# A change to a kernel

A Trainium2 kernel in Tile for eight cores. Each change is traced through the code before it is run; then its result is given, and at the end why.

## The inputs

From the reference program:

~~~python
kernel_name = 'mk_recurrent_d1_jaxref_r4_306570'
~~~

The reference program's inputs, by name, type and shape, before any split over the cores:

~~~text
L0_attn_x: bfloat16 [8, 2048, 256]
L0_attn_Wqkv: bfloat16 [256, 768]
L0_attn_bqkv: bfloat16 [768]
L0_attn_Wg: bfloat16 [256, 682]
L0_attn_bg: bfloat16 [682]
L0_attn_Wu: bfloat16 [256, 682]
L0_attn_bu: bfloat16 [682]
L0_attn_Wd: bfloat16 [682, 256]
L0_attn_bd: bfloat16 [256]
L0_attn_g1: bfloat16 [256]
L0_attn_b1: bfloat16 [256]
L0_attn_g2: bfloat16 [256]
L0_attn_b2: bfloat16 [256]
L0_ffn_weight: bfloat16 [256, 256]
~~~

## The kernel

This version passes the check below.

~~~python
import concourse.bass as bass
import concourse.tile as tile
from concourse import mybir
from concourse.libnrt import (
    PhysicalAddress,
    get_dma_mask_from_physical,
    logical_to_physical_core_id,
)
from concourse.masks import make_identity
BF = mybir.dt.bfloat16
F32 = mybir.dt.float32
ACT = mybir.ActivationFunctionType
ALU = mybir.AluOpType
D = 256
H = 682
NT = 16
HT = 6
HR = 42
JORD = (0, 1, 2, 3, 5, 4)
LN_EPS = 1e-5
ATTN_EPS = 1e-6
GRP = [(0,), (1, 2), (3, 4), (5,), (6,), (7,)]
CHUNKS = [(2 * p, 2) for p in range(7)] + [(14, 1), (15, 1)]
PE, ACTE, DVE, POOL = "PE", "ACT", "DVE", "POOL"
SLOTS = {
    "A": 2, "B": 4, "F": 2, "nk": 3, "ek": 3, "kp": 4, "nq": 2, "eq": 3, "y": 16,
    "hat": 8, "sg": 4, "u": 3, "x1T": 2, "sq": 2, "hT": 2, "small": 1000,
}
class Plan:
    def __init__(self):
        self.ops = []
        self.writers = {}
        self.users = {}
        self.tags = {}
    def op(self, eng, dur, fn, reads=(), writes=(), alloc=None, bias=0.0, after=(), tag=None):
        i = len(self.ops)
        pred = set(after)
        for k in reads:
            pred.update(self.writers[k])
        for k in writes:
            self.writers.setdefault(k, []).append(i)
        for k in list(reads) + list(writes):
            if k in self.tags:
                self.users[k].append(i)
        if alloc:
            for k, t in alloc:
                self.tags[k] = t
                self.users[k] = [i]
        self.ops.append(
            dict(eng=eng, dur=dur, fn=fn, pred=pred, alloc=alloc or [], bias=bias, tag=tag)
        )
        return i
    def order(self):
        ops = self.ops
        n = len(ops)
        succ = [[] for _ in range(n)]
        for i, o in enumerate(ops):
            for p in o["pred"]:
                succ[p].append(i)
        lat = lambda a, b: (
            0.2 if ops[a]["eng"] != ops[b]["eng"] else (0.0 if ops[a]["eng"] == PE else 0.14)
        )
        bl = [0.0] * n
        for i in range(n - 1, -1, -1):
            bl[i] = ops[i]["dur"] + max([bl[j] + lat(i, j) for j in succ[i]], default=0.0)
        prio = [bl[i] + ops[i]["bias"] for i in range(n)]
        held = {}
        for k, us in self.users.items():
            for u in us:
                held.setdefault(u, []).append(k)
        left = {k: len(us) for k, us in self.users.items()}
        kend = {}
        free = {t: [0.0] * c for t, c in SLOTS.items()}
        fin = [None] * n
        npred = [len(o["pred"]) for o in ops]
        cand = {i for i in range(n) if npred[i] == 0}
        clock = {o["eng"]: 0.0 for o in ops}
        out = []
        while cand:
            best = {}
            for i in cand:
                o = ops[i]
                r = clock[o["eng"]]
                for p in o["pred"]:
                    r = max(r, fin[p] + lat(p, i))
                ok = True
                for _, t in o["alloc"]:
                    need = sum(1 for _, t2 in o["alloc"] if t2 == t)
                    if len(free[t]) < need:
                        ok = False
                        break
                    r = max(r, sorted(free[t])[need - 1])
                if ok:
                    best.setdefault(o["eng"], []).append((r, i))
            pick = None
            for e, lst in best.items():
                m = min(lst)[0]
                w = [(r, i) for r, i in lst if r <= m + 0.12]
                r, i = max(w, key=lambda x: (prio[x[1]], -x[1]))
                if pick is None or r < pick[0]:
                    pick = (r, i)
            assert pick is not None, "no free slot"
            r, i = pick
            o = ops[i]
            for _, t in o["alloc"]:
                free[t].remove(min(free[t]))
            fin[i] = r + o["dur"]
            clock[o["eng"]] = fin[i]
            cand.remove(i)
            out.append((r, i))
            for k in held.get(i, ()):
                kend[k] = max(kend.get(k, 0.0), fin[i])
                left[k] -= 1
                if left[k] == 0:
                    free[self.tags[k]].append(kend[k] + 0.1)
            for j in succ[i]:
                npred[j] -= 1
                if npred[j] == 0:
                    cand.add(j)
        assert len(out) == n
        out.sort()
        return out
def input_shard_spec():
    return {"L0_attn_x": (("core_a", "core_b", "hbm"), None, None)}
def kernel(tc, ins, outs):
    nc = tc.nc
    out = outs[0]
    x_d = ins["L0_attn_x"]
    xv = x_d.rearrange("b (p t) d -> p (b t) d", p=128)
    ov = out.rearrange("b (p t) d -> p b t d", p=128)
    with (
        tc.tile_pool(name="const", bufs=1) as cp,
        tc.tile_pool(name="big", bufs=1) as bp,
        tc.tile_pool(name="work", bufs=2) as wp,
        tc.tile_pool(name="small", bufs=4) as sp,
        tc.tile_pool(name="psum", bufs=1, space=bass.MemoryType.PSUM) as pp,
    ):
        X = [bp.tile([128, 4, D], BF, name=f"x{g}") for g in range(4)]
        rows_q = cp.tile([2, 128], BF, name="rows_q")
        rows = cp.tile([16, 128], BF, name="rows")
        kb = cp.tile([2, 2, D], BF, name="kb")
        wqkv = cp.tile([128, 2, 768], BF, name="wqkv")
        wt_raw = cp.tile([128, 2, D], BF, name="wt_raw")
        wr = cp.tile([128, 2, 128], BF, name="wr")
        wd = cp.tile([128, HT, D], BF, name="wd")
        wgu = [cp.tile([128, 2, 640], BF, name=f"wgu{i}") for i in range(2)]
        bqkv = ins["L0_attn_bqkv"]
        pos1 = cp.tile([128, 1], F32, name="pos1")
        warm = cp.tile([128, 1], F32, name="warm")
        nc.gpsimd.memset(pos1[:], 1.0)
        wz = cp.tile([128, 512], BF, name="wz")
        nc.vector.memset(wz[:], 0.0)
        nc.vector.memset(kb[:], 1.0)
        nc.vector.memset(rows[:], 0.0)
        nc.vector.memset(wr[:], 0.0)
        for h in range(2):
            nc.sync.dma_start(out=X[0][:, 2 * h : 2 * h + 2, :], in_=xv[:, 2 * h : 2 * h + 2, :])
        wqkv_d = ins["L0_attn_Wqkv"].rearrange("(k p) e -> p k e", p=128)
        nc.sync.dma_start(out=wqkv[:, :, 0:256], in_=wqkv_d[:, :, 0:256])
        nc.sync.dma_start(out=X[1][:], in_=xv[:, 4:8, :])
        nc.scalar.activation(warm[:], pos1[:], ACT.Exp)
        nc.scalar.dma_start(out=wqkv[:, :, 256:512], in_=wqkv_d[:, :, 256:512])
        nc.scalar.dma_start(
            out=kb[0:1, :, :],
            in_=bqkv[256:512].rearrange("(o r c) -> o r c", o=1, r=1).broadcast_to([1, 2, D]),
        )
        def row_load(tl, r, ap, n):
            k = n // 128
            nc.scalar.dma_start(
                out=tl[r : r + k, :], in_=ap[0 : k * 128].rearrange("(r c) -> r c", c=128)
            )
            if n % 128:
                nc.scalar.dma_start(
                    out=tl[r + k : r + k + 1, 0 : n % 128],
                    in_=ap[k * 128 : n].rearrange("(o c) -> o c", o=1),
                )
        row_load(rows_q, 0, bqkv, 256)
        nc.sync.dma_start(
            out=wt_raw[:], in_=ins["L0_ffn_weight"].rearrange("(k p) e -> p k e", p=128)
        )
        for g in range(2, 4):
            nc.sync.dma_start(out=X[g][:], in_=xv[:, 4 * g : 4 * g + 4, :])
        nc.sync.dma_start(out=wqkv[:, :, 512:768], in_=wqkv_d[:, :, 512:768])
        row_load(rows, 0, ins["L0_attn_bg"], H)
        row_load(rows, 6, ins["L0_attn_bu"], H)
        def bcast_load(name, ap):
            t = cp.tile([128, D], BF, name=name)
            nc.sync.dma_start(
                out=t[:],
                in_=ap.rearrange("(o c) -> o c", o=1).broadcast_to([128, D]),
            )
            return t
        def small_row(r, ap):
            nc.sync.dma_start(
                out=rows[r : r + 2, :], in_=ap.rearrange("(r c) -> r c", c=128)
            )
        small_row(12, ins["L0_attn_g1"])
        small_row(14, ins["L0_attn_b1"])
        bv_bc = bcast_load("bv_bc", bqkv[512:768])
        g2_bc = bcast_load("g2_bc", ins["L0_attn_g2"])
        b2_bc = bcast_load("b2_bc", ins["L0_attn_b2"])
        for i, nm in enumerate(("L0_attn_Wg", "L0_attn_Wu")):
            src = ins[nm].rearrange("(k p) h -> p k h", p=128)
            nc.sync.dma_start(out=wgu[i][:], in_=src[:, :, 0:640])
            nc.sync.dma_start(out=wr[:, :, 64 * i : 64 * i + HR], in_=src[:, :, 640:H])
        nc.sync.dma_start(
            out=wd[:, 0:5, :],
            in_=ins["L0_attn_Wd"][0:640, :].rearrange("(k p) e -> p k e", p=128),
        )
        nc.sync.dma_start(out=wd[0:HR, 5, :], in_=ins["L0_attn_Wd"][640:H, :])
        nc.sync.dma_start(
            out=wd[HR : HR + 1, 5, :], in_=ins["L0_attn_bd"].rearrange("(o c) -> o c", o=1)
        )
        pid = nc.sync.partition_id()
        ident = cp.tile([128, 128], BF, name="ident")
        ones2 = cp.tile([2, 128], BF, name="ones2")
        onesf = cp.tile([128, 128], F32, name="onesf")
        mhalf = cp.tile([128, 4], F32, name="mhalf")
        xn = [bp.tile([128, 4, 258], BF, name=f"xn{g}") for g in range(4)]
        xnT = [bp.tile([128, 2, 512], BF, name=f"xnT{g}") for g in range(4)]
        qpT = [bp.tile([128, 2, 512], BF, name=f"qpT{g}") for g in range(4)]
        gate = [bp.tile([128, 4, D], BF, name=f"gate{g}") for g in range(4)]
        gz = [bp.tile([128, 4, D], BF, name=f"gz{g}") for g in range(4)]
        res = [bp.tile([128, 4, D], BF, name=f"res{g}") for g in range(4)]
        mine = [bp.tile([128, n * D], BF, name=f"mine{i}") for i, (_, n) in enumerate(CHUNKS)]
        every = [
            bp.tile([128, 7, n * D], BF, name=f"every{i}") for i, (_, n) in enumerate(CHUNKS)
        ]
        hT = [bp.tile([128, HT, 512], BF, name=f"hT{i}") for i in range(2)]
        bq1 = cp.tile([128, 2], F32, name="bq1")
        nbq = cp.tile([128, 2], F32, name="nbq")
        cols = cp.tile([128, 16], F32, name="cols")
        wscale = cp.tile([128, 1], F32, name="wscale")
        wtern = cp.tile([128, 2, D], BF, name="wtern")
        wT = cp.tile([128, 2, D], BF, name="wT")
        kvs = cp.tile([128, 2, D + 1], BF, name="kvs")
        rden = cp.tile([128, 16], F32, name="rden")
        wsum = cp.tile([128, 1], F32, name="wsum")
        thr = cp.tile([128, 2], F32, name="thr")
        mm = cp.tile([128, 2, D], BF, name="mm")
        mT = cp.tile([128, 2, D], BF, name="mT")
        ks = cp.tile([128, 2], F32, name="ks")
        de = cp.tile([128, 16], F32, name="de")
        sums = [cp.tile([128, 8], F32, name=f"sums{g}") for g in range(len(GRP))]
        P = Plan()
        op = P.op
        W = {}
        def psum(key, shape, dt, tag):
            W[key] = pp.tile(shape, dt, name="ps_" + tag, tag=tag, bufs=SLOTS[tag])
            return W[key]
        def work(key, shape, dt, tag):
            W[key] = wp.tile(shape, dt, name=tag, tag=tag, bufs=SLOTS[tag])
            return W[key]
        def f():
            make_identity(nc, ident[:])
            nc.gpsimd.memset(mhalf[:], -0.5)
        op(POOL, 0.5, f, writes=["ident", "mhalf"], bias=500)
        def f():
            nc.vector.memset(ones2[:], 1.0)
            nc.vector.memset(onesf[:], 1.0)
            for g in range(4):
                nc.vector.memset(xn[g][:, :, D : D + 1], 1.0)
        op(DVE, 1.2, f, writes=["ones"], bias=500)
        def f():
            for i in range(2):
                nc.gpsimd.memset(hT[i][0:64, 5, :], 1.0)
        op(POOL, 1.0, f, writes=["hones"], bias=-300)
        def dma(key, t):
            P.ops.append(
                dict(eng="D" + str(key), dur=t, fn=None, pred=set(), alloc=[], bias=1000, tag=None)
            )
            P.writers[key] = [len(P.ops) - 1]
        dma(("X", 0, 0), 2.3)
        dma(("X", 0, 1), 2.8)
        dma("wqkv", 5.0)
        dma(("X", 1, 0), 5.0)
        dma(("X", 1, 1), 5.0)
        dma(("X", 2, 0), 8.0)
        dma(("X", 2, 1), 8.0)
        dma(("X", 3, 0), 9.0)
        dma(("X", 3, 1), 9.0)
        dma("wt_raw", 9.0)
        dma("rows_q", 5.0)
        dma("kb", 5.0)
        dma("rest", 20.0)
        def f():
            wup = psum("wup", [128, 512], F32, "A")
            for i in range(10):
                nc.tensor.matmul(wup[:], ident[:], wz[:], start=(i == 0), stop=(i == 9))
        op(PE, 4.2, f, reads=["ident"], alloc=[("wup", "A")], bias=500)
        def f():
            rq = psum("rq", [128, 512], BF, "A")
            nc.tensor.transpose(rq[:, 0:2], rows_q[:], ident[0:2, 0:2])
        op(PE, 0.06, f, reads=["rows_q", "ident"], writes=["rq"], alloc=[("rq", "A")], bias=60)
        def f():
            nc.vector.tensor_scalar(bq1[:], W["rq"][:, 0:2], 1.0, None, ALU.add)
            nc.vector.tensor_scalar(nbq[:], W["rq"][:, 0:2], -1.0, None, ALU.mult)
        op(DVE, 0.14, f, reads=["rq"], writes=["bq"], bias=60)
        def f():
            rp = psum("rp", [128, 512], BF, "A")
            nc.tensor.transpose(rp[:, 0:16], rows[:], ident[0:16, 0:16])
        op(PE, 0.06, f, reads=["rest", "ident"], writes=["rp"], alloc=[("rp", "A")])
        op(DVE, 0.08, lambda: nc.vector.tensor_copy(out=cols[:], in_=W["rp"][:, 0:16]),
           reads=["rp"], writes=["cols"])
        def f():
            wabs = wp.tile([128, 2 * D], F32, name="wabs", bufs=1)
            nc.scalar.activation(
                wabs[:], wt_raw[:].rearrange("p k e -> p (k e)"), ACT.Abs, accum_out=wsum[:]
            )
        op(ACTE, 0.62, f, reads=["wt_raw"], writes=["wsum"])
        def f():
            sps = psum("sps", [128, 512], F32, "A")
            nc.tensor.matmul(sps[:, 0:1], onesf[:], wsum[:], start=True, stop=True)
        op(PE, 0.25, f, reads=["wsum", "ones"], writes=["sps"], alloc=[("sps", "A")])
        def f():
            nc.vector.tensor_scalar(
                wscale[:], W["sps"][:, 0:1], 1.0 / 65536.0, 1e-5, ALU.mult, ALU.max
            )
            nc.vector.tensor_scalar(thr[:, 0:1], wscale[:], 0.5, None, ALU.mult)
            nc.vector.tensor_scalar(thr[:, 1:2], wscale[:], -0.5, None, ALU.mult)
        op(DVE, 0.4, f, reads=["sps"], writes=["thr"])
        def f():
            wlo = wp.tile([128, 2, D], BF, name="wlo", bufs=1)
            W["wlo"] = wlo
            nc.vector.tensor_scalar(wlo[:], wt_raw[:], thr[:, 1:2], None, ALU.is_lt)
        op(DVE, 0.26, f, reads=["thr"], writes=["wlo"])
        op(DVE, 0.66, lambda: nc.vector.scalar_tensor_tensor(
            wtern[:], wt_raw[:], thr[:, 0:1], W["wlo"][:], ALU.is_gt, ALU.subtract),
           reads=["wlo"], writes=["wtern"])
        def f():
            wps = psum("wps", [128, 2, 512], BF, "A")
            for i in range(2):
                for k in range(2):
                    nc.tensor.transpose(
                        wps[:, i, k * 128 : (k + 1) * 128],
                        wtern[:, k, i * 128 : (i + 1) * 128], ident[:],
                    )
        op(PE, 0.26, f, reads=["wtern", "ident"], writes=["wps"], alloc=[("wps", "A")])
        op(DVE, 0.6, lambda: nc.vector.tensor_copy(out=wT[:], in_=W["wps"][:, :, 0:D]),
           reads=["wps"], writes=["wT"])
        exps = []
        bq_ = [56, 50, 20, 15]
        projs = []
        def stats_ops(pre, srcs, tag, n, bias, rd):
            def f():
                mv = sp.tile([128, n, 2], F32, name="mv", tag=tag + "mv")
                W[pre, "mv"] = mv
                sts = []
                for src in srcs():
                    st = sp.tile([128, 6], F32, name="st", tag=tag + "st", bufs=8)
                    nc.vector.bn_stats(st[:], src)
                    sts.append(st)
                for i, st in enumerate(sts):
                    nc.vector.bn_aggr(mv[:, i, :], st[:])
                ve = sp.tile([128, n], F32, name="ve", tag=tag + "ve")
                W[pre, "ve"] = ve
                nc.vector.tensor_scalar(ve[:], mv[:, :, 1], LN_EPS, None, ALU.add)
            op(DVE, 0.335 * n + 0.08 * n + 0.3, f, reads=rd, writes=[(pre, "ve")], bias=bias)
            def f():
                rs = sp.tile([128, n], F32, name="rs", tag=tag + "rs")
                W[pre, "rs"] = rs
                nc.gpsimd.tensor_tensor(rs[:], W[pre, "ve"][:], mhalf[:, 0:n], ALU.pow)
            op(POOL, 0.35 + 0.16 * n, f, reads=[(pre, "ve"), "mhalf"], writes=[(pre, "rs")],
               bias=bias)
        def xn_op(g, h, t, eng, pre, b):
            def f():
                e = nc.vector if eng == DVE else nc.gpsimd
                e.tensor_scalar(
                    xn[g][:, t, 0:D], X[g][:, t, :], W[pre, "mv"][:, t - b, 0:1],
                    W[pre, "rs"][:, t - b : t - b + 1], ALU.subtract, ALU.mult,
                )
            op(eng, 0.26 if eng == DVE else 1.29, f, reads=[(pre, "rs"), "ones"],
               writes=[("xn", g, h)], bias=40 + (3 - g) * 6)
        acc = []
        def falloc():
            for i in range(2):
                acc.append(psum(f"acc{i}", [128, 512], F32, "F"))
        m_first = [True]
        m_count = [0]
        for g in range(4):
            b1 = 40 + (3 - g) * 6
            for h in range(2):
                pre = ("p1", g, h)
                stats_ops(
                    pre, lambda g=g, h=h: [X[g][:, 2 * h + j, :] for j in range(2)], "p1", 2,
                    b1, [("X", g, h)],
                )
                for t in (2 * h, 2 * h + 1):
                    eng = POOL if (g >= 2 or (g == 1 and h)) else DVE
                    xn_op(g, h, t, eng, pre, 2 * h)
            for h in range(2):
                def f(g=g, h=h):
                    tp = psum(("tp", g, h), [128, 2, 256], BF, "A")
                    for j in range(2):
                        for k in range(2):
                            nc.tensor.transpose(
                                tp[:, k, j * 128 : (j + 1) * 128],
                                xn[g][:, 2 * h + j, k * 128 : (k + 1) * 128], ident[:],
                            )
                op(PE, 0.27, f, reads=[("xn", g, h), "ident"], writes=[("tp", g, h)],
                   alloc=[(("tp", g, h), "A")], bias=b1)
                eng = DVE if h else ACTE
                def f(g=g, h=h, eng=eng):
                    c = nc.vector.tensor_copy if eng == DVE else nc.scalar.copy
                    c(out=xnT[g][:, :, 256 * h : 256 * h + 256], in_=W["tp", g, h][:])
                op(eng, 0.33 if eng == DVE else 0.48, f, reads=[("tp", g, h)],
                   writes=[("xnT", g, h)], bias=b1)
            for h in range(2):
                def f(g=g, h=h):
                    ps = psum(("kps", g, h), [128, 2, D], F32, "B")
                    nc.tensor.matmul(
                        ps[:].rearrange("p a b -> p (a b)"), ones2[:],
                        kb[:].rearrange("p a b -> p (a b)"), start=True, stop=False,
                        skip_group_check=True,
                    )
                    for j in range(2):
                        t = 2 * h + j
                        for k in range(2):
                            nc.tensor.matmul(
                                ps[:, j, :], xnT[g][:, k, t * 128 : (t + 1) * 128],
                                wqkv[:, k, 256:512], start=False, stop=(k == 1),
                                skip_group_check=True,
                            )
                i = op(PE, 0.79, f, reads=[("xnT", g, h), "wqkv", "kb", "ones"],
                   writes=[("kps", g, h)], alloc=[(("kps", g, h), "B")], bias=b1)
                projs.append(i)
                def f(g=g, h=h):
                    nk = work(("nk", g, h), [128, 2, D], F32, "nk")
                    nc.scalar.activation(
                        nk[:], W["kps", g, h][:], ACT.Relu, scale=-1.0, bias=pos1[:]
                    )
                op(ACTE, 0.57, f, reads=[("kps", g, h)], writes=[("nk", g, h)],
                   alloc=[(("nk", g, h), "nk")], bias=b1)
                def f(g=g, h=h):
                    ek = work(("ek", g, h), [128, 2, D], BF, "ek")
                    nc.scalar.activation(ek[:], W["nk", g, h][:], ACT.Exp, scale=-1.0)
                exps.append(op(ACTE, 0.52, f, reads=[("nk", g, h)], writes=[("ek", g, h)],
                               alloc=[(("ek", g, h), "ek")], bias=b1))
                def f(g=g, h=h):
                    kp = work(("kp", g, h), [128, 2, D], BF, "kp")
                    nc.vector.tensor_tensor(
                        kp[:], W["ek", g, h][:], W["kps", g, h][:], ALU.max
                    )
                op(DVE, 0.6, f, reads=[("ek", g, h), ("kps", g, h)], writes=[("kp", g, h)],
                   alloc=[(("kp", g, h), "kp")], bias=b1)
                def f(g=g, h=h):
                    if not acc:
                        falloc()
                    for j in range(2):
                        t = 2 * h + j
                        for i in range(2):
                            nc.tensor.matmul(
                                acc[i][:, 0 : D + 1],
                                W["kp", g, h][:, j, i * 128 : (i + 1) * 128],
                                xn[g][:, t, 0 : D + 1],
                                start=(g == 0 and t == 0), stop=(g == 3 and t == 3),
                                skip_group_check=True,
                            )
                first = g == 0 and h == 0
                op(PE, 0.53, f, reads=[("kp", g, h), ("xn", g, h)] + ([] if first else ["acc"]),
                   writes=["acc"], alloc=[("acc0", "F"), ("acc1", "F")] if first else None,
                   bias=b1)
                if not first:
                    for k in ("acc0", "acc1"):
                        P.users[k].append(len(P.ops) - 1)
            for i in range(2):
                def f(g=g, i=i):
                    qs = psum(("qs", g, i), [128, 512], F32, "B")
                    for k in range(2):
                        nc.tensor.matmul(
                            qs[:], wqkv[:, k, i * 128 : (i + 1) * 128], xnT[g][:, k, :],
                            start=(k == 0), stop=(k == 1),
                        )
                op(PE, 0.525, f, reads=[("xnT", g, 0), ("xnT", g, 1), "wqkv"],
                   writes=[("qs", g, i)], alloc=[(("qs", g, i), "B")], bias=bq_[g])
                projs.append(len(P.ops) - 1)
                def f(g=g, i=i):
                    nq = work(("nq", g, i), [128, 512], F32, "nq")
                    nc.scalar.activation(
                        nq[:], W["qs", g, i][:], ACT.Relu, scale=-1.0, bias=nbq[:, i : i + 1]
                    )
                op(ACTE, 0.57, f, reads=[("qs", g, i), "bq"], writes=[("nq", g, i)],
                   alloc=[(("nq", g, i), "nq")], bias=bq_[g])
                def f(g=g, i=i):
                    eq = work(("eq", g, i), [128, 512], BF, "eq")
                    nc.scalar.activation(eq[:], W["nq", g, i][:], ACT.Exp, scale=-1.0)
                exps.append(op(ACTE, 0.52, f, reads=[("nq", g, i)], writes=[("eq", g, i)],
                               alloc=[(("eq", g, i), "eq")], bias=bq_[g]))
                def f(g=g, i=i):
                    nc.vector.scalar_tensor_tensor(
                        qpT[g][:, i, :], W["qs", g, i][:], bq1[:, i : i + 1],
                        W["eq", g, i][:], ALU.add, ALU.max,
                    )
                op(DVE, 0.66, f, reads=[("qs", g, i), ("eq", g, i)], writes=[("qpT", g)],
                   bias=bq_[g])
        def kvuse():
            for k in ("acc0", "acc1"):
                P.users[k].append(len(P.ops) - 1)
        op(DVE, 0.33, lambda: nc.vector.tensor_copy(out=mm[:, 0, :], in_=acc[0][:, 0:D]),
           reads=["acc"], writes=["mm"], bias=60)
        kvuse()
        op(ACTE, 0.27, lambda: nc.scalar.copy(out=mm[:, 1, :], in_=acc[1][:, 0:D]),
           reads=["acc"], writes=["mm"], bias=60)
        kvuse()
        def f():
            for i in range(2):
                nc.vector.tensor_copy(out=ks[:, i : i + 1], in_=acc[i][:, D : D + 1])
            nc.vector.tensor_copy(out=kvs[:, :, D], in_=ks[:])
        op(DVE, 0.4, f, reads=["acc"], writes=["ks"], bias=55)
        kvuse()
        def f():
            mps = psum("mps", [128, 2, 256], BF, "A")
            for i in range(2):
                for k in range(2):
                    nc.tensor.transpose(
                        mps[:, k, i * 128 : (i + 1) * 128],
                        mm[:, i, k * 128 : (k + 1) * 128], ident[:],
                    )
        op(PE, 0.26, f, reads=["mm", "ident"], writes=["mps"], alloc=[("mps", "A")], bias=60)
        op(DVE, 0.33, lambda: nc.vector.tensor_copy(out=mT[:], in_=W["mps"][:]),
           reads=["mps"], writes=["mT"], bias=60)
        def f():
            kvp = psum("kvp", [128, 2, D], F32, "F")
            for i in range(2):
                for k in range(2):
                    nc.tensor.matmul(
                        kvp[:, i, :], mT[:, k, i * 128 : (i + 1) * 128], wqkv[:, k, 512:768],
                        start=(k == 0), stop=(k == 1),
                    )
        op(PE, 0.525, f, reads=["mT"], writes=["kvp"], alloc=[("kvp", "F")], bias=60)
        for i in range(2):
            op(DVE, 0.4, lambda i=i: nc.vector.scalar_tensor_tensor(
                kvs[:, i, 0:D], bv_bc[:], ks[:, i : i + 1], W["kvp"][:, i, :],
                ALU.mult, ALU.add), reads=["kvp", "ks", "rest"], writes=["kvs"], bias=60)
        pend = {}
        t2op = {}
        last = len(GRP) - 1
        def sl2(p):
            return p // 2, slice(2 * (p % 2), 2 * (p % 2) + 2)
        def gate_ops(p, b2):
            g, sl = sl2(p)
            def f():
                gp = psum(("gp", p), [128, 2, D], F32, "B")
                for j in range(2):
                    t = 2 * (p % 2) + j
                    for k in range(2):
                        nc.tensor.matmul(
                            gp[:, j, :], xnT[g][:, k, t * 128 : (t + 1) * 128],
                            wT[:, k, :], start=(k == 0), stop=(k == 1),
                        )
            op(PE, 0.525, f, reads=["wT", ("xnT", g, p % 2)], writes=[("gp", p)],
               alloc=[(("gp", p), "B")], bias=b2, after=projs)
            op(ACTE, 0.57, lambda: nc.scalar.activation(
                gate[g][:, sl, :], W["gp", p][:], ACT.Silu, scale=wscale[:]),
               reads=[("gp", p), "thr"], writes=[("gate", p)], bias=b2, after=exps)
            op(POOL, 1.11, lambda: nc.gpsimd.tensor_tensor(
                res[g][:, sl, :], gate[g][:, sl, :],
                b2_bc[:].unsqueeze(1).broadcast_to([128, 2, D]), ALU.mult),
               reads=[("gate", p), "rest"], writes=[("res0", p)], bias=b2,
               after=[pend["pow0"]] if "pow0" in pend else [])
            op(POOL, 1.11, lambda: nc.gpsimd.tensor_tensor(
                res[g][:, sl, :], res[g][:, sl, :], X[g][:, sl, :], ALU.add),
               reads=[("res0", p)], writes=[("res", p)], bias=b2)
            op(DVE, 0.335, lambda: nc.vector.tensor_tensor(
                gz[g][:, sl, :], gate[g][:, sl, :],
                g2_bc[:].unsqueeze(1).broadcast_to([128, 2, D]), ALU.mult),
               reads=[("gate", p), "rest"], writes=[("gz", p)], bias=b2)
        def dn_ops(g4, bias, after):
            def f():
                dn = psum(("dn", g4), [128, 512], F32, "A")
                for t in range(4):
                    for k in range(2):
                        nc.tensor.matmul(
                            dn[:, t : t + 1], qpT[g4][:, k, t * 128 : (t + 1) * 128],
                            kvs[:, k, D : D + 1], start=(k == 0), stop=(k == 1),
                        )
            op(PE, 0.21, f, reads=["ks", ("qpT", g4)], writes=[("dn", g4), ("dnx", g4)],
               after=after, alloc=[(("dn", g4), "A")], bias=bias)
            def f():
                sl = slice(4 * g4, 4 * g4 + 4)
                nc.vector.tensor_scalar(
                    de[:, sl], W["dn", g4][:, 0:4], ATTN_EPS, None, ALU.add
                )
                nc.vector.reciprocal(rden[:, sl], de[:, sl])
            op(DVE, 0.27, f, reads=[("dn", g4)], writes=[("rden", g4)], bias=bias)
        def attn_ops(c, ba):
            n = 2 * len(GRP[c])
            for q, p in enumerate(GRP[c]):
                g, _ = sl2(p)
                aft = [t2op[c - 2]] if c > 1 else []
                if ("dn", g) not in P.writers:
                    dn_ops(g, ba + 0.5, aft)
                def f(p=p, g=g):
                    nm = psum(("nm", p), [128, 2, D], F32, "A")
                    for j in range(2):
                        t = 2 * (p % 2) + j
                        for k in range(2):
                            nc.tensor.matmul(
                                nm[:, j, :], qpT[g][:, k, t * 128 : (t + 1) * 128],
                                kvs[:, k, 0:D], start=(k == 0), stop=(k == 1),
                            )
                op(PE, 0.525, f, reads=["kvs", ("dnx", g), ("qpT", g)], writes=[("nm", p)],
                   alloc=[(("nm", p), "A")], bias=ba, after=aft)
                for j in range(2):
                    t = 2 * q + j
                    tt = 2 * p + j
                    def f(p=p, g=g, j=j, t=t, tt=tt):
                        y = work(("y", tt), [128, D], BF, "y")
                        nc.vector.scalar_tensor_tensor(
                            y[:], W["nm", p][:, j, :], rden[:, tt : tt + 1],
                            xn[g][:, tt % 4, 0:D], ALU.mult, ALU.add,
                            accum_out=sums[c][:, t : t + 1],
                        )
                    op(DVE, 0.46, f, reads=[("nm", p), ("rden", g)], writes=[("y", tt)],
                       alloc=[(("y", tt), "y")], bias=ba)
                    def f(t=t, tt=tt):
                        sq = work(("sq", tt), [128, D], BF, "sq")
                        nc.scalar.activation(
                            sq[:], W["y", tt][:], ACT.Square,
                            accum_out=sums[c][:, 4 + t : 5 + t],
                        )
                    op(ACTE, 0.4, f, reads=[("y", tt)], writes=[("ss", c)],
                       alloc=[(("sq", tt), "sq")], bias=ba)
            def f():
                m = sp.tile([128, 4], F32, name="m1")
                q = sp.tile([128, 4], F32, name="q1")
                v = sp.tile([128, 4], F32, name="v1")
                W["m1", c], W["v1", c] = m, v
                su, ss = sums[c][:, 0:n], sums[c][:, 4 : 4 + n]
                m, q, v = m[:, 0:n], q[:, 0:n], v[:, 0:n]
                nc.vector.tensor_scalar(m, su, 1.0 / D, None, ALU.mult)
                nc.vector.tensor_scalar(q, ss, 1.0 / D, LN_EPS, ALU.mult, ALU.add)
                nc.vector.tensor_tensor(v, m, m, ALU.mult)
                nc.vector.tensor_tensor(v, q, v, ALU.subtract)
                nc.vector.tensor_scalar(v, v, LN_EPS, None, ALU.max)
            op(DVE, 0.65, f, reads=[("ss", c)], writes=[("v1", c)], bias=ba)
            def f():
                rs = sp.tile([128, 4], F32, name="rs1")
                W["rs1", c] = rs
                nc.gpsimd.tensor_tensor(rs[:, 0:n], W["v1", c][:, 0:n], mhalf[:, 0:n], ALU.pow)
            i = op(POOL, 0.35 + 0.16 * n, f, reads=[("v1", c)], writes=[("rs1", c)], bias=ba)
            pend.setdefault("pow0", i)
            t0 = 2 * GRP[c][0]
            for t in range(n):
                def f(t=t, tt=t0 + t):
                    hat = work(("hat", tt), [128, D], BF, "hat")
                    nc.vector.tensor_scalar(
                        hat[:], W["y", tt][:], W["m1", c][:, t : t + 1],
                        W["rs1", c][:, t : t + 1], ALU.subtract, ALU.mult,
                    )
                op(DVE, 0.26, f, reads=[("rs1", c), ("y", t0 + t)], writes=[("hatd", c)],
                   alloc=[(("hat", t0 + t), "hat")], bias=ba)
            def f():
                tp = psum(("tp2", c), [128, 2, 512], BF, "A")
                for t in range(n):
                    for k in range(2):
                        nc.tensor.transpose(
                            tp[:, k, t * 128 : (t + 1) * 128],
                            W["hat", t0 + t][:, k * 128 : (k + 1) * 128], ident[:],
                        )
            i = op(PE, 0.14 * n, f, reads=[("hatd", c)], writes=[("tp2", c)],
                   alloc=[(("tp2", c), "A")], bias=ba)
            t2op[c] = i
            for t in range(n):
                P.users["hat", t0 + t].append(i)
            def f():
                x1T = work(("x1T", c), [128, 2, 512], BF, "x1T")
                nc.scalar.activation(
                    x1T[:, 0, 0 : n * 128], W["tp2", c][:, 0, 0 : n * 128], ACT.Identity,
                    scale=cols[:, 12:13], bias=cols[:, 14:15],
                )
            i = op(ACTE, 0.24 + 0.107 * n, f, reads=[("tp2", c), "cols"], writes=[("x1T", c)],
                   alloc=[(("x1T", c), "x1T")], bias=ba)
            if c == 0:
                op(DVE, 0.4, lambda: nc.vector.tensor_scalar(
                    W["x1T", c][:, 1, 0 : n * 128], W["tp2", c][:, 1, 0 : n * 128],
                    cols[:, 13:14], cols[:, 15:16], ALU.mult, ALU.add),
                   reads=[("tp2", c)], writes=[("x1T", c)], bias=ba, after=[i])
            else:
                op(ACTE, 0.24 + 0.107 * n, lambda: nc.scalar.activation(
                    W["x1T", c][:, 1, 0 : n * 128], W["tp2", c][:, 1, 0 : n * 128],
                    ACT.Identity, scale=cols[:, 13:14], bias=cols[:, 15:16]),
                   reads=[("tp2", c)], writes=[("x1T", c)], bias=ba, after=[i])
        def ffn_ops(c, b2):
            nt = 128 * 2 * len(GRP[c])
            pt = 0.025 + nt / 1950.0
            for j in JORD:
                bj = b2 + 0.4 * (6 - JORD.index(j))
                rd = [("x1T", c), "rest"]
                if j < 5:
                    for w in range(2):
                        def f(j=j, w=w):
                            if w == 0:
                                for ww in range(2):
                                    psum(("gu", c, j, ww), [128, 512], F32, "B")
                            p = W["gu", c, j, w]
                            for k in range(2):
                                nc.tensor.matmul(
                                    p[:, 0:nt], wgu[w][:, k, j * 128 : (j + 1) * 128],
                                    W["x1T", c][:, k, 0:nt], start=(k == 0), stop=(k == 1),
                                )
                        op(PE, 2 * pt, f, reads=rd, writes=[("gu", c, j, w)],
                           alloc=None if w else [(("gu", c, j, 0), "B"), (("gu", c, j, 1), "B")],
                           bias=bj, after=[len(P.ops) - 1] if w else [])
                        if w:
                            P.users["gu", c, j, 1].append(len(P.ops) - 1)
                    a, b = ("gu", c, j, 0), ("gu", c, j, 1)
                else:
                    def f():
                        p = psum(("gu", c, 5, 0), [128, 512], F32, "B")
                        for k in range(2):
                            nc.tensor.matmul(
                                p[:, 0:nt], wr[:, k, :], W["x1T", c][:, k, 0:nt],
                                start=(k == 0), stop=(k == 1),
                            )
                    op(PE, 2 * pt, f, reads=rd, writes=[("gu", c, 5, 0)],
                       alloc=[(("gu", c, 5, 0), "B")], bias=bj)
                    a = b = ("gu", c, 5, 0)
                n = 128 if j < 5 else HR
                o = 0 if j < 5 else 64
                def f(j=j, a=a, n=n):
                    sg = work(("sg", c, j), [128, 512], BF, "sg")
                    nc.scalar.activation(
                        sg[0:n, 0:nt], W[a][0:n, 0:nt], ACT.Silu, bias=cols[0:n, j : j + 1]
                    )
                op(ACTE, 0.15 + nt / 1200.0, f, reads=[a, "cols"], writes=[("sg", c, j)],
                   alloc=[(("sg", c, j), "sg")], bias=bj, after=exps)
                def f(j=j, b=b, n=n, o=o):
                    nc.vector.scalar_tensor_tensor(
                        hT[c % 2][0:n, j, 0:nt], W[b][o : o + n, 0:nt],
                        cols[0:n, 6 + j : 7 + j], W["sg", c, j][0:n, 0:nt],
                        ALU.add, ALU.mult,
                    )
                fst = j == JORD[0]
                op(DVE, 0.13 + nt / 960.0, f, reads=[b, ("sg", c, j), "hones"]
                   + ([] if fst else [("hT", c)]), writes=[("h", c, j)],
                   alloc=[(("hT", c), "hT")] if fst else None, bias=bj)
                if fst:
                    P.writers["hT", c] = [len(P.ops) - 1]
            for q, p in enumerate(GRP[c]):
                down_ops(c, q, p, b2 + 0.5 * (1 - q))
        def down_ops(c, q, p, bd):
            g, sl = sl2(p)
            def f():
                fp = psum(("fp", p), [128, 2, D], F32, "F")
                for jj in range(2):
                    t = 2 * q + jj
                    for k in range(2):
                        nc.tensor.matmul(
                            fp[:, jj, k * 128 : (k + 1) * 128],
                            W["x1T", c][:, k, t * 128 : (t + 1) * 128], ident[:],
                            start=True, stop=False, skip_group_check=True,
                        )
            prev = op(PE, 0.27, f, reads=[("x1T", c)], writes=[("fp0", p)],
                      alloc=[(("fp", p), "F")], bias=bd)
            for j in JORD:
                kk = 128 if j < 5 else HR + 1
                def f(j=j, kk=kk):
                    for jj in range(2):
                        t = 2 * q + jj
                        nc.tensor.matmul(
                            W["fp", p][:, jj, :],
                            hT[c % 2][0:kk, j, t * 128 : (t + 1) * 128], wd[0:kk, j, :],
                            start=False, stop=(j == JORD[-1]), skip_group_check=True,
                        )
                prev = op(PE, 0.265, f, reads=[("h", c, j), "rest"],
                          writes=[("fpx", p, j)], bias=bd, after=[prev])
                P.users["fp", p].append(prev)
                P.users["hT", c].append(prev)
            P.writers["fpd", p] = [prev]
            pre = ("p3", p)
            stats_ops(
                pre, lambda: [W["fp", p][:, jj, :] for jj in range(2)], "p3", 2, bd,
                [("fpd", p)],
            )
            P.users["fp", p].append(len(P.ops) - 2)
            if c < last:
                def f():
                    mv, rs = W[pre, "mv"], W[pre, "rs"]
                    nm = sp.tile([128, 2], F32, name="nmr")
                    W["nmr", p] = nm
                    nc.vector.scalar_tensor_tensor(
                        nm[:], mv[:, :, 0], -1.0, rs[:], ALU.mult, ALU.mult
                    )
                op(DVE, 0.07, f, reads=[(pre, "rs")], writes=[("nmr", p)], bias=bd)
                def f():
                    u = work(("u", p), [128, 2, D], BF, "u")
                    for jj in range(2):
                        nc.scalar.activation(
                            u[:, jj, :], W["fp", p][:, jj, :], ACT.Identity,
                            scale=W[pre, "rs"][:, jj : jj + 1],
                            bias=W["nmr", p][:, jj : jj + 1],
                        )
                i = op(ACTE, 0.9, f, reads=[("nmr", p)], writes=[("u", p)],
                       alloc=[(("u", p), "u")], bias=bd)
                P.users["fp", p].append(i)
                e = nc.gpsimd if c < last - 1 else nc.vector
                i = op(POOL if c < last - 1 else DVE, 1.11 if c < last - 1 else 0.335,
                       lambda: e.tensor_tensor(
                    W["u", p][:], W["u", p][:], gz[g][:, sl, :], ALU.mult),
                       reads=[("u", p), ("gz", p)], writes=[("ua", p)], bias=bd)
                def f():
                    nc.vector.tensor_tensor(
                        mine[p][:].rearrange("p (t d) -> p t d", t=2),
                        W["u", p][:], res[g][:, sl, :], ALU.add,
                    )
                i = op(DVE, 0.335, f, reads=[("ua", p), ("res", p)], writes=[("mine", p)],
                       bias=bd)
                P.users["u", p].append(i)
            else:
                def f():
                    u = work(("u", p), [128, 2, D], BF, "u")
                    for jj in range(2):
                        nc.vector.scalar_tensor_tensor(
                            u[:, jj, :], W["fp", p][:, jj, :], W[pre, "mv"][:, jj, 0:1],
                            gz[g][:, 2 * (p % 2) + jj, :], ALU.subtract, ALU.mult,
                        )
                i = op(DVE, 0.8, f, reads=[(pre, "ve"), ("gz", p)], writes=[("u", p)],
                       alloc=[(("u", p), "u")], bias=bd)
                P.users["fp", p].append(i)
                for jj in range(2):
                    def f(jj=jj):
                        nc.vector.scalar_tensor_tensor(
                            mine[p + jj][:], W["u", p][:, jj, :], W[pre, "rs"][:, jj : jj + 1],
                            res[g][:, 2 * (p % 2) + jj, :], ALU.mult, ALU.add,
                        )
                    i = op(DVE, 0.4, f, reads=[("u", p), (pre, "rs"), ("res", p)],
                           writes=[("mine", p + jj)], bias=bd + 1 - jj)
                    P.users["u", p].append(i)
            for m in (p, p + 1) if c == last else (p,):
                def f(m=m):
                    store_own(m)
                    send(pend["cc"], m)
                    store(m)
                op(POOL, 0.3, f, reads=[("mine", m)], writes=[("sent", m)], bias=bd)
        left = 16
        for c in range(len(GRP)):
            left -= 2 * len(GRP[c])
            b2 = left * 2.25
            if c == 0:
                gate_ops(0, b2)
            attn_ops(c, b2 + 5)
            for p in GRP[c]:
                if p:
                    gate_ops(p, b2)
            ffn_ops(c, b2)
        def send(cc, c):
            for arm in tc.SwitchCoreId([mybir.EngineType.Pool]):
                rank = arm.logical % 8
                if rank == 0:
                    cc.wait_entry_barrier(synchronizes=[])
                    cc.wait_inc(cc.sems[c], sum(_masks(arm)), acquire=[every[c][:]])
                    continue
                dst = PhysicalAddress.from_phys(
                    logical_to_physical_core_id(arm.logical - rank, arm.node_id_4),
                    node_id=arm.node_id_4,
                )
                cc.remote_dma(
                    every[c][:, rank - 1, :], mine[c][:],
                    remote_sem=cc.sems[c], pid=dst.pnc, routing_id=dst.rid,
                    dma_engine_mask=get_dma_mask_from_physical(arm.pa.phys, dst.phys),
                )
        def store(c):
            t0, n = CHUNKS[c]
            nc.sync.dma_start(
                out=ov[:, 1:8, t0 : t0 + n, :],
                in_=every[c][:].rearrange("p r (t d) -> p r t d", t=n),
                cond=pid < 1,
            )
        def store_own(c):
            t0, n = CHUNKS[c]
            nc.sync.dma_start(
                out=ov[:, 0, t0 : t0 + n, :],
                in_=mine[c][:].rearrange("p (t d) -> p t d", t=n),
                cond=pid < 1,
            )
        seq = P.order()
        ET = mybir.EngineType
        with tc.manual_schedule(engines={ET.PE, ET.Activation, ET.DVE, ET.Pool}):
            with tc.collective(
                replica_groups=[list(range(8))], shared_outs=[e[:] for e in every],
                sems=len(CHUNKS),
            ) as cc:
                pend["cc"] = cc
                for _, i in seq:
                    if P.ops[i]["fn"]:
                        P.ops[i]["fn"]()
def _masks(arm):
    base = arm.logical - arm.logical % 8
    dst = logical_to_physical_core_id(base, arm.node_id_4)
    return [
        bin(
            get_dma_mask_from_physical(
                logical_to_physical_core_id(base + r, arm.node_id_4), dst
            )
        ).count("1")
        for r in range(1, 8)
    ]
~~~

## The check

Each version is built for the chip and then run in the instruction-level simulator with its race detector on. The run must end, and the outputs must be finite and agree with the reference within bounds. A version can fail by a data race, a semaphore race, a deadlock, NaN or inf, wrong values, a read of memory that it has not written, or a refusal by the build. The simulator fills memory that was never written with NaN and refuses most reads of bytes that still belong to an earlier tile. Tile gives a tile its slot at its first write; tiles of one tag take their slots in the order in which the code first writes them, while other ready work may be reordered; a deadlock over slots is found when the kernel is built.

## Change 1, to the kernel above

~~~diff
--- before.py
+++ after.py
@@ -158,7 +158,6 @@
         wqkv_d = ins["L0_attn_Wqkv"].rearrange("(k p) e -> p k e", p=128)
         nc.sync.dma_start(out=wqkv[:, :, 0:256], in_=wqkv_d[:, :, 0:256])
         nc.sync.dma_start(out=X[1][:], in_=xv[:, 4:8, :])
-        nc.scalar.activation(warm[:], pos1[:], ACT.Exp)
         nc.scalar.dma_start(out=wqkv[:, :, 256:512], in_=wqkv_d[:, :, 256:512])
         nc.scalar.dma_start(
             out=kb[0:1, :, :],
@@ -174,6 +173,7 @@
                     out=tl[r + k : r + k + 1, 0 : n % 128],
                     in_=ap[k * 128 : n].rearrange("(o c) -> o c", o=1),
                 )
+        nc.scalar.activation(warm[:], pos1[:], ACT.Exp)
         row_load(rows_q, 0, bqkv, 256)
         nc.sync.dma_start(
             out=wt_raw[:], in_=ins["L0_ffn_weight"].rearrange("(k p) e -> p k e", p=128)
@@ -237,7 +237,6 @@
         rden = cp.tile([128, 16], F32, name="rden")
         wsum = cp.tile([128, 1], F32, name="wsum")
         thr = cp.tile([128, 2], F32, name="thr")
-        mm = cp.tile([128, 2, D], BF, name="mm")
         mT = cp.tile([128, 2, D], BF, name="mT")
         ks = cp.tile([128, 2], F32, name="ks")
         de = cp.tile([128, 16], F32, name="de")
@@ -352,14 +351,13 @@
                     sts.append(st)
                 for i, st in enumerate(sts):
                     nc.vector.bn_aggr(mv[:, i, :], st[:])
-                ve = sp.tile([128, n], F32, name="ve", tag=tag + "ve")
-                W[pre, "ve"] = ve
-                nc.vector.tensor_scalar(ve[:], mv[:, :, 1], LN_EPS, None, ALU.add)
-            op(DVE, 0.335 * n + 0.08 * n + 0.3, f, reads=rd, writes=[(pre, "ve")], bias=bias)
+            op(DVE, 0.335 * n + 0.08 * n + 0.1, f, reads=rd, writes=[(pre, "ve")], bias=bias)
             def f():
                 rs = sp.tile([128, n], F32, name="rs", tag=tag + "rs")
                 W[pre, "rs"] = rs
-                nc.gpsimd.tensor_tensor(rs[:], W[pre, "ve"][:], mhalf[:, 0:n], ALU.pow)
+                nc.gpsimd.tensor_scalar(
+                    rs[:], W[pre, "mv"][:, :, 1], LN_EPS, -0.5, ALU.add, ALU.pow
+                )
             op(POOL, 0.35 + 0.16 * n, f, reads=[(pre, "ve"), "mhalf"], writes=[(pre, "rs")],
                bias=bias)
         def xn_op(g, h, t, eng, pre, b):
@@ -448,12 +446,20 @@
                         falloc()
                     for j in range(2):
                         t = 2 * h + j
+                        fl = dict(
+                            start=(g == 0 and t == 0), stop=(g == 3 and t == 3),
+                            skip_group_check=True,
+                        )
                         for i in range(2):
                             nc.tensor.matmul(
-                                acc[i][:, 0 : D + 1],
+                                acc[i][:, 0:D], xn[g][:, t, i * 128 : (i + 1) * 128],
+                                W["kp", g, h][:, j, :], **fl,
+                            )
+                        for i in range(2):
+                            nc.tensor.matmul(
+                                acc[i][:, D : D + 1],
                                 W["kp", g, h][:, j, i * 128 : (i + 1) * 128],
-                                xn[g][:, t, 0 : D + 1],
-                                start=(g == 0 and t == 0), stop=(g == 3 and t == 3),
+                                xn[g][:, t, D : D + 1], start=False, stop=False,
                                 skip_group_check=True,
                             )
                 first = g == 0 and h == 0
@@ -496,11 +502,11 @@
         def kvuse():
             for k in ("acc0", "acc1"):
                 P.users[k].append(len(P.ops) - 1)
-        op(DVE, 0.33, lambda: nc.vector.tensor_copy(out=mm[:, 0, :], in_=acc[0][:, 0:D]),
-           reads=["acc"], writes=["mm"], bias=60)
+        op(DVE, 0.33, lambda: nc.vector.tensor_copy(out=mT[:, 0, :], in_=acc[0][:, 0:D]),
+           reads=["acc"], writes=["mT"], bias=60)
         kvuse()
-        op(ACTE, 0.27, lambda: nc.scalar.copy(out=mm[:, 1, :], in_=acc[1][:, 0:D]),
-           reads=["acc"], writes=["mm"], bias=60)
+        op(ACTE, 0.27, lambda: nc.scalar.copy(out=mT[:, 1, :], in_=acc[1][:, 0:D]),
+           reads=["acc"], writes=["mT"], bias=60)
         kvuse()
         def f():
             for i in range(2):
@@ -508,17 +514,6 @@
             nc.vector.tensor_copy(out=kvs[:, :, D], in_=ks[:])
         op(DVE, 0.4, f, reads=["acc"], writes=["ks"], bias=55)
         kvuse()
-        def f():
-            mps = psum("mps", [128, 2, 256], BF, "A")
-            for i in range(2):
-                for k in range(2):
-                    nc.tensor.transpose(
-                        mps[:, k, i * 128 : (i + 1) * 128],
-                        mm[:, i, k * 128 : (k + 1) * 128], ident[:],
-                    )
-        op(PE, 0.26, f, reads=["mm", "ident"], writes=["mps"], alloc=[("mps", "A")], bias=60)
-        op(DVE, 0.33, lambda: nc.vector.tensor_copy(out=mT[:], in_=W["mps"][:]),
-           reads=["mps"], writes=["mT"], bias=60)
         def f():
             kvp = psum("kvp", [128, 2, D], F32, "F")
             for i in range(2):
@@ -561,7 +556,9 @@
             op(POOL, 1.11, lambda: nc.gpsimd.tensor_tensor(
                 res[g][:, sl, :], res[g][:, sl, :], X[g][:, sl, :], ALU.add),
                reads=[("res0", p)], writes=[("res", p)], bias=b2)
-            op(DVE, 0.335, lambda: nc.vector.tensor_tensor(
+            e = nc.gpsimd if 3 <= p < 6 else nc.vector
+            op(POOL if 3 <= p < 6 else DVE, 1.11 if 3 <= p < 6 else 0.335,
+               lambda: e.tensor_tensor(
                 gz[g][:, sl, :], gate[g][:, sl, :],
                 g2_bc[:].unsqueeze(1).broadcast_to([128, 2, D]), ALU.mult),
                reads=[("gate", p), "rest"], writes=[("gz", p)], bias=b2)
@@ -629,15 +626,18 @@
                 su, ss = sums[c][:, 0:n], sums[c][:, 4 : 4 + n]
                 m, q, v = m[:, 0:n], q[:, 0:n], v[:, 0:n]
                 nc.vector.tensor_scalar(m, su, 1.0 / D, None, ALU.mult)
+                nc.vector.scalar_tensor_tensor(
+                    v, su, -1.0 / (D * D), su, ALU.mult, ALU.mult
+                )
                 nc.vector.tensor_scalar(q, ss, 1.0 / D, LN_EPS, ALU.mult, ALU.add)
-                nc.vector.tensor_tensor(v, m, m, ALU.mult)
-                nc.vector.tensor_tensor(v, q, v, ALU.subtract)
-                nc.vector.tensor_scalar(v, v, LN_EPS, None, ALU.max)
-            op(DVE, 0.65, f, reads=[("ss", c)], writes=[("v1", c)], bias=ba)
+                nc.vector.tensor_tensor(v, q, v, ALU.add)
+            op(DVE, 0.4, f, reads=[("ss", c)], writes=[("v1", c)], bias=ba)
             def f():
                 rs = sp.tile([128, 4], F32, name="rs1")
                 W["rs1", c] = rs
-                nc.gpsimd.tensor_tensor(rs[:, 0:n], W["v1", c][:, 0:n], mhalf[:, 0:n], ALU.pow)
+                nc.gpsimd.tensor_scalar(
+                    rs[:, 0:n], W["v1", c][:, 0:n], LN_EPS, -0.5, ALU.max, ALU.pow
+                )
             i = op(POOL, 0.35 + 0.16 * n, f, reads=[("v1", c)], writes=[("rs1", c)], bias=ba)
             pend.setdefault("pow0", i)
             t0 = 2 * GRP[c][0]
@@ -800,11 +800,12 @@
                     W["u", p][:], W["u", p][:], gz[g][:, sl, :], ALU.mult),
                        reads=[("u", p), ("gz", p)], writes=[("ua", p)], bias=bd)
                 def f():
-                    nc.vector.tensor_tensor(
+                    (nc.gpsimd if c < last - 2 else nc.vector).tensor_tensor(
                         mine[p][:].rearrange("p (t d) -> p t d", t=2),
                         W["u", p][:], res[g][:, sl, :], ALU.add,
                     )
-                i = op(DVE, 0.335, f, reads=[("ua", p), ("res", p)], writes=[("mine", p)],
+                i = op(POOL if c < last - 2 else DVE, 1.11 if c < last - 2 else 0.335, f,
+                       reads=[("ua", p), ("res", p)], writes=[("mine", p)],
                        bias=bd)
                 P.users["u", p].append(i)
             else:
~~~

### Trace

1. Hunks in order.
 - (a) The `warm` activation moves below two scalar-queue DMAs and the `row_load` definition.
 - (b) The `mm` tile is dropped.
 - (c) `stats_ops` loses the `ve` tile, and `rs` comes from a GpSimd `tensor_scalar` on `mv[:, :, 1]`; tags `p1mv`, `p3mv`, `p1rs`, `p3rs`.
 - (d) The `acc` matmuls swap operands for columns 0:256, and column 256 gets its own matmul; both F banks.
 - (e) The copies out of `acc` write `mT` directly.
 - (f) The `mps` transposes and their copy go; tag A loses one tile.
 - (g) `gz` for p = 3, 4, 5 moves to GpSimd.
 - (h) The variance arithmetic in `attn_ops` changes, and its max and pow move into one GpSimd op.
 - (i) `mine` for c = 0, 1, 2 moves to GpSimd.

2. Hunk (a). `warm` is written only by this activation and read nowhere. Its input `pos1` is set by `nc.gpsimd.memset(pos1[:], 1.0)` earlier. The two DMAs now ahead of it touch `wqkv` and `kb`, not `warm`. Only timing is affected.

3. Hunk (c), values. Before: `ve = mv[:, :, 1] + LN_EPS`, then `ve ** mhalf` with -0.5. Now: `LN_EPS, -0.5, ALU.add, ALU.pow`, the same (var + 1e-5)^-0.5. The shape is [128, 2], read with element step 2 from a [128, 2, 2] fp32 SBUF tile. GpSimd may read SBUF, and neither operand is PSUM. Is any `W[pre, "ve"]` read left? The last group's `u` op names `(pre, "ve")` only as a plan key, and reads `W[pre, "mv"]`. The key is still produced by the stats op, which sets `W[pre, "mv"]` before the pow body runs.

4. Hunk (c), slots. `mv` now has a GpSimd reader. Could its four slots close a cycle? In pass 1 there are eight tiles. Tile 5, group (2,0), reuses the slot of (0,0), whose last readers are two DVE `xn` ops fed by data planned at 2.3, against 8.0 for (2,0). Tile 8, (3,1), waits for the GpSimd `xn` ops of (1,1). Those need `rs` of (1,1), whose stats are due at 5.0 rather than 9.0, and carry bias 52 against 40. Both `mv` readers existed in effect before: every `xn` read followed `rs`, so the tile is not held longer. For `p3`, an `fp` holds one of two F slots until `u` is made, and before the last group `u` follows `rs` through `nmr`, so four `mv` tiles suffice. No cycle appears.

5. Hunk (d), algebra. Formerly `acc[i]` held kp block i transposed times xn: partitions are key features, columns are x features. The transposes then gave `mT[:, k, i*128:...]` = `mm[:, i, k*128:...]` transposed: partitions are x features of block k, columns all 256 key features. The new lines take `xn[g][:, t, i * 128 : (i + 1) * 128]` as stationary and `W["kp", g, h][:, j, :]` as moving, so `acc[i]` has x features of block i on partitions and 256 key features in columns. That is `mT[:, i, :]` exactly. Operands are bf16, K = 128, M = 128, N = 256.

6. The key-sum column. `acc[i][:, D:D+1]` gets kp block i transposed times `xn[..., D:D+1]`, the ones column set by `nc.vector.memset(xn[g][:, :, D : D + 1], 1.0)`. Partition = key feature of block i, the same as before, so `ks` and `kvs[:, :, D]` keep their meaning. Two layouts therefore share one bank, in disjoint columns: 0:256 by x feature and 256 by key feature. `bv_bc * ks + kvp` uses ks by key feature, and `kvp[:, i, :]` has partitions from `mT[:, k, i*128:...]`, key block i. They agree.

7. Written bits. Is column 256 seeded properly when its matmul always has `start=False`? First trip, g = 0, t = 0: both `acc[i][:, 0:D]` matmuls carry start, then the column matmuls. The Trainium skill's PSUM page says that a first_mm matmul clears the bits over the whole 2 KiB bank on the quadrants it writes (all four here), and a later one without the flag overwrites where clear. Column 256 at byte 1024 lies in the same bank, so it is overwritten, not added to stale data. At t = 1 start is false, and both regions accumulate. Does any later start clear it? `start=(g == 0 and t == 0)` holds once only per bank. Middle trip g = 2, t = 1: plain accumulation. `acc0` and `acc1` are also the first tiles of tag F, so no earlier tile's sums lie there.

8. Order across ops. Could another `acc` op run ahead of the one with start? Each later op has `["acc"]` among its reads, so the plan lists it after all earlier writers, and the skill's tensor-engine page has matmuls complete in program order. Within the op the start matmul precedes the column matmul in code.

9. The column group never carries `stop=True`. At the last trip the main matmul carries stop and the column matmul follows with `stop=False`. The skill says that last_mm behaves as 0x0, and that a synchronised read of a partial sum is allowed. Both new forms pass `skip_group_check=True`. How the build treats an unclosed group beyond that flag is not printed; a small risk remains.

10. Hunks (b), (e), (f). Who writes `mT` before `kvp`? DVE writes `mT[:, 0, :]` from `acc[0]`, ACT writes `mT[:, 1, :]` from `acc[1]`, and both list `writes=["mT"]`; `kvp` reads `["mT"]`. No use of `mm`, `W["mps"]` or key `"mm"` survives. `kvp` takes an F slot: both `acc` keys have the three `kvuse()` readers, including the `ks` op, so the plan frees a slot only after `ks`, and `kvp` is listed after it. The removed wait through the transposes is thus replaced. DVE's `ks` read of `acc[1]` beside ACT's copy is one tile on two engines, which Tile serialises by bank.

11. Hunk (g). `e` is local to each `gate_ops` call, so the lambda binds the right engine. `gate`, `g2_bc` and `gz` are SBUF bf16. `("gz", p)` is still the key read by `ua` or the final `u`; for p = 3, 4, 5 the reader is the GpSimd `ua` op (c = 2, 3). The condition 3 <= p < 6 matches in engine, duration and body.

12. Hunk (h). `v = su * (-1/D²) * su` is -(mean²); `q = ss/D + LN_EPS`; `v = q + v` is variance + eps. The GpSimd op takes `max` with 1e-5 and then power -0.5: the old arithmetic with rounding-level differences. `v` does not alias `su`, and `m` is still written for `hat`. Partitions and columns 0:n match `rs[:, 0:n]`. Is `m` still written under its name before use? The first `tensor_scalar(m, ...)` remains, and `hat` follows `rs1`.

13. Hunk (i). `c < last - 2` gives c = 0, 1, 2, that is p = 0 to 4. The inputs `u` (GpSimd `ua`), `res` (GpSimd) and `mine` are SBUF. Can the next GpSimd op, `store_own` and `send`, see stale bytes? The skill's GPSIMD page warns that consecutive Pool instructions are no barrier; but Tile makes the semaphores from the tile accesses of `mine`. `P.users["u", p]` still receives this op, so `u` is freed after it. More GpSimd load delays `u` release but adds no dependency back to GpSimd from behind it.

14. Space: `mm` and `ve` go away, one PSUM use of tag A goes away, and nothing is added. A, B and F remain 2 + 4 + 2 = 8 banks.

15. Weighing: no certain fault was met. The riskiest new access is the first `start=False` matmul onto column 256 of each `acc` bank; `start=(g == 0 and t == 0)` on the earlier matmul onto columns 0:256 of the same bank clears that bank's bits. Residual doubt lies in the unclosed column group and in the reshuffled schedule. The forecast is that the version passes.

Verdict before the run: it passes the check (chance of passing: 82 in 100).

### Result

The version was refused by the build.

~~~text
AssertionError: tensor_scalar on nc.gpsimd: op0=add and op1=pow must each be one of bypass, add, subtract, mult, max, min, is_equal, is_gt, is_ge, is_le, is_lt, the Pool engine's TENSOR_SCALAR op set (neuron-cc: NCC_IXCG966 "Instruction engine check failed (Pool)"; a bit-vector op pair is a Vector-engine-only form there, NCC_IBIR766). not_equal and the bit-vector ops run on nc.vector.tensor_scalar; divide, pow, mod and abs_max on neither engine's tensor_scalar
~~~

## Trying a fix

The build refuses a `tensor_scalar` on `nc.gpsimd` with op0=add and op1=pow: pow is outside the Pool engine's TENSOR_SCALAR op set, and the vector engine's `tensor_scalar` lacks it too. The line is `rs[:], W[pre, "mv"][:, :, 1], LN_EPS, -0.5, ALU.add, ALU.pow` in `stats_ops`. Change 1 put it in place of a GpSimd `tensor_tensor` whose exponent was `mhalf`, a form that the passing kernel used. The `rs1` body has the same slip, with `ALU.max, ALU.pow`. A repair can supply the power by `tensor_tensor` against `mhalf`, which is still set to -0.5. The add and the max are allowed ops and can stay on GpSimd, writing `rs` in place; moving them back to DVE would undo what the change set out to do.

~~~diff
--- before.py
+++ after.py
@@ -356,7 +356,6 @@
                 rs = sp.tile([128, n], F32, name="rs", tag=tag + "rs")
                 W[pre, "rs"] = rs
-                nc.gpsimd.tensor_scalar(
-                    rs[:], W[pre, "mv"][:, :, 1], LN_EPS, -0.5, ALU.add, ALU.pow
-                )
+                nc.gpsimd.tensor_scalar(rs[:], W[pre, "mv"][:, :, 1], LN_EPS, None, ALU.add)
+                nc.gpsimd.tensor_tensor(rs[:], rs[:], mhalf[:, 0:n], ALU.pow)
             op(POOL, 0.35 + 0.16 * n, f, reads=[(pre, "ve"), "mhalf"], writes=[(pre, "rs")],
                bias=bias)
@@ -637,6 +636,7 @@
                 W["rs1", c] = rs
                 nc.gpsimd.tensor_scalar(
-                    rs[:, 0:n], W["v1", c][:, 0:n], LN_EPS, -0.5, ALU.max, ALU.pow
+                    rs[:, 0:n], W["v1", c][:, 0:n], LN_EPS, None, ALU.max
                 )
+                nc.gpsimd.tensor_tensor(rs[:, 0:n], rs[:, 0:n], mhalf[:, 0:n], ALU.pow)
             i = op(POOL, 0.35 + 0.16 * n, f, reads=[("v1", c)], writes=[("rs1", c)], bias=ba)
             pend.setdefault("pow0", i)
~~~

Both powers return to the accepted `tensor_tensor` form, and the remaining scalar ops are add and max, both in the listed set. Each pair runs in place on one small SBUF tile over the same partitions, and Tile orders the two accesses, so no tile or space is added. What may still show is a fault that the refusal hid: the `start=False` column group in `acc`, or a slot order changed by the new plan. Passing is the likelier outcome. Chance of passing: 83 in 100.

The patched version passed the check.

The run confirms that the build accepts both replaced powers and that the whole version meets the check; it was not run on a chip, and neither edit was tested alone. The patch cures the fault for the check. It gives up the fusion: each power body now issues two GpSimd instructions, while the planned duration stays `0.35 + 0.16 * n`, the place left to adjust. Putting the add and the max back on DVE would have undone only that part of the change.

## Why change 1 failed

The deciding rule comes from the message: an operator is legal per instruction and engine, and a Pool `tensor_scalar` takes its operators from a fixed list. Before the change, these lines kept to it because the power was a GpSimd `tensor_tensor` with the exponent tile `mhalf`, and the add and the max ran on DVE. The assertion is raised as the instruction is built, so the second power was never reached.

On a chip. The build refuses this version, so no program exists and nothing reaches a chip.

The trace in hindsight. Step 3 went wrong. It proved the value equal and cleared the operands with "GpSimd may read SBUF, and neither operand is PSUM". That tests memory and shape only; it was assumed that an operator legal in `tensor_tensor` is legal in `tensor_scalar`. Step 12 repeated this for `rs1`.

The printed code gave a hint: the original kept a whole tile, `nc.gpsimd.memset(mhalf[:], -0.5)`, only to feed the power on GpSimd as a second tensor. No GpSimd `tensor_scalar` of the original used `pow`; `xn_op` used `ALU.subtract, ALU.mult`, both in the list. The operator list itself stands only in the message.

Step 15's "no certain fault was met" is false: both fused powers were certain ones. Step 12's algebra holds: D is 256, so the factors `1.0 / D` and `-1.0 / (D * D)` are powers of two, and old and new differ by no more than rounding. The accumulator steps 5 to 8 concern lines outside the repair; the patched version keeps those lines and its pass is consistent with them, the unclosed column group of step 9 included.

To carry over. When a change moves arithmetic into another instruction or onto another engine, check each operator against what that instruction takes on that engine; `pow` being accepted in a GpSimd `tensor_tensor` says nothing about `pow` in a `tensor_scalar`, which takes it on neither GpSimd nor the vector engine.
